# A change to a kernel

A Trainium2 kernel in raw Bass for eight cores. Each change is traced through the code before it is run; then its result is given, and at the end why.

## The inputs

From the reference program:

~~~python
kernel_name = 'mk_seq_preln_d1_jaxref_4096_05d227'
def setup_inputs(seed: int = 0):
    np.random.seed(seed)
    _w = jnp.asarray
    def _L0_attn_setup():
        import jax, jax.numpy as jnp
        import numpy as np
        DIM = 4096
        N_HEADS = 32
        HEAD_DIM = DIM // N_HEADS
        key = jax.random.key(seed)
        k0, k1, k2, k3, k4 = jax.random.split(key, 5)
        B, T = (2, 2048)
        x = jax.random.normal(k0, (B, T, DIM), dtype=jnp.float32)
        s = 1.0 / np.sqrt(DIM)
        wq = jax.random.normal(k1, (DIM, DIM), dtype=jnp.float32) * s
        wk = jax.random.normal(k2, (DIM, HEAD_DIM), dtype=jnp.float32) * s
        wv = jax.random.normal(k3, (DIM, HEAD_DIM), dtype=jnp.float32) * s
        wo = jax.random.normal(k4, (DIM, DIM), dtype=jnp.float32) * s
        return {'x': x, 'wq': wq, 'wk': wk, 'wv': wv, 'wo': wo}
    _L0_attn_in = _L0_attn_setup()
    def _L0_ffn_setup():
        import jax, jax.numpy as jnp
        import numpy as np
        B, S, D, O, E, R = (2, 4096, 4096, 4096, 8, 16)
        TOP_K = 2
        SCALING = 32.0 / 16.0
        key = jax.random.key(seed)
        k = jax.random.split(key, 6)
        x = jax.random.normal(k[0], (B, S, D), dtype=jnp.float32)
        W_base = jax.random.normal(k[1], (O, D), dtype=jnp.float32) * 0.02
        b_base = jax.random.normal(k[2], (O,), dtype=jnp.float32) * 0.02
        W_router = jax.random.normal(k[3], (E, D), dtype=jnp.float32) * 0.01
        lora_A = jax.random.normal(k[4], (E, R, D), dtype=jnp.float32) * (1.0 / np.sqrt(D))
        lora_B = jax.random.normal(k[5], (E, O, R), dtype=jnp.float32) * 0.02
        return {'x': x, 'W_base': W_base, 'b_base': b_base, 'W_router': W_router, 'lora_A': lora_A, 'lora_B': lora_B}
    _L0_ffn_in = _L0_ffn_setup()
    _d = {
        "L0_attn_x": _L0_attn_in["x"],
        "L0_attn_wq": _L0_attn_in["wq"],
        "L0_attn_wk": _L0_attn_in["wk"],
        "L0_attn_wv": _L0_attn_in["wv"],
        "L0_attn_wo": _L0_attn_in["wo"],
        "L0_ffn_W_base": _L0_ffn_in["W_base"],
        "L0_ffn_b_base": _L0_ffn_in["b_base"],
        "L0_ffn_W_router": _L0_ffn_in["W_router"],
        "L0_ffn_lora_A": _L0_ffn_in["lora_A"],
        "L0_ffn_lora_B": _L0_ffn_in["lora_B"],
    }
    _x0 = _d["L0_attn_x"]
    _d["L0_attn_x"] = jax.random.normal(jax.random.fold_in(jax.random.key(seed), 1), (1, 8192, 4096), dtype=_x0.dtype)
    del _x0
    return _d
~~~

## The kernel

This version passes the check below. Parts that the changes do not touch are left out, as marked.

~~~python
import contextlib
import numpy as np
import ml_dtypes
import concourse.bass as bass
import concourse.mybir as mybir
from concourse.bass_utils import run_bass_kernel_spmd
from concourse.alu_op_type import AluOpType as OP
F32 = mybir.dt.float32
BF16 = mybir.dt.bfloat16
AF = mybir.ActivationFunctionType
bf = ml_dtypes.bfloat16
D = 4096
# ... lines 13 to 15 left out
NEARLY = 8
NENT = 64
SCALE = 1.0 / float(np.sqrt(128.0))
# ... lines 19 to 26 left out
         + [(s, tt) for half in (LOW, HIGH) for s in (6, 7) for tt in half]
         + [(s, tt) for half in (LOW, HIGH) for s in (8, 9, 10) for tt in half]
         + [(s, tt) for s in range(11, 16) for tt in range(8)])
UNIT_OF = {u: n for n, u in enumerate(UNITS)}
FINAL_UNIT = [max(n for n, u in enumerate(UNITS) if u[0] == s) for s in range(16)]
QUARTER_UNIT = [UNIT_OF[(7, 3)] - 1 + (10 * k) // 16 for k in range(16)] + [
    UNIT_OF[(8, 0)] + (3 * k) // 4 for k in range(16)]
QUARTERS_AT = {n: [k for k in range(32) if QUARTER_UNIT[k] == n] for n in QUARTER_UNIT}
ROUTER_AT = {QUARTER_UNIT[4 * tt + 3] + 1: tt for tt in range(8)}
EXPERT_AT = {QUARTER_UNIT[4 * tt + 3] + 2: tt for tt in range(8)}
def n_batches(e):
    return e // 2 + 1
FIRST_BATCH = [sum(n_batches(x) for x in range(e)) for e in range(NENT + 1)]
NBATCH = FIRST_BATCH[NENT]
# ... lines 41 to 46 stand in the diff
        p -= NU
    return AT_POS.get(p)
def sums_of(e):
    n, first = (e + 1) // 4, FIRST_BATCH[e]
    parts = max(1, (n + 3) // 4)
    out = []
    for i in range(parts):
        size = n // parts + (i < n % parts)
        rest = (e + 1) % 4 if i == parts - 1 else 0
        out.append((e, first, size, rest >= 2, rest % 2 == 1))
        first += 2 * size
    return out
SUMS = [x for e in range(NENT) for x in sums_of(e)]
SUMS_BY = [sum(1 for x in SUMS if x[0] < e) for e in range(NENT + 1)]
def last_batch(k):
    e, first, size, pair, single = SUMS[k]
    return first + 2 * size + pair + single - 1
STEPS = [(k, i) for k in range(len(SUMS)) for i in range(1, max(SUMS[k][2], 1) + 1)]
def is_end(n):
    k, i = STEPS[n]
    return i == max(SUMS[k][2], 1)
END_STEP = {STEPS[n][0]: n for n in range(len(STEPS)) if is_end(n)}
STEP_OF = {}
for n, (k, i) in enumerate(STEPS):
    first = SUMS[k][1]
    reads = range(first + 2 * i if i > 1 else first, first + 2 * i + 2)
    for b in (range(first, last_batch(k) + 1) if is_end(n) else reads):
        STEP_OF.setdefault(b, n)
def sum_ticks():
    add, den, inv = [], [], []
    for n, (k, i) in enumerate(STEPS):
        e, first = SUMS[k][0], SUMS[k][1]
        if not is_end(n):
            add.append(first + 2 * i + 1)
            continue
        a = max(last_batch(k), den[SUMS[k - NRED][0]] if k >= NRED else 0)
        add.append(a)
        if k == SUMS_BY[e + 1] - 1:
            d = max(a + (6 if e >= 12 else 4), den[-1] + 1 if e else 0)
            den.append(d)
            inv.append((d, d + 1) if e >= 12 else (d, d))
    for b in range(NBATCH):
        old = before_in_slot(b)
        assert old is None or add[STEP_OF[old]] < b
    assert add == sorted(add)
    return add, den, inv
NRED = 4
ADD_TICK, DEN_TICK, INV_TICK = sum_ticks()
# ... lines 95 to 101 stand in the diff
        if b + 1 == FIRST_BATCH[e + 1]:
            copy.append(max(pv[b] - (e >= 12), INV_TICK[e - 1][1] if e else 0))
    assert all(pv[b] <= b + NU - 1 for b in range(NBATCH))
    return pv, copy
PV_TICK, COPY_TICK = weighted_ticks()
LAST_TICK = max(PV_TICK[-1], INV_TICK[-1][1], COPY_TICK[-1])
NBUF = 3
def buffer_uses():
    uses = []
    for tick in range(LAST_TICK + 1):
        if tick < NBATCH:
            uses.append(("scores", tick))
        uses += [("den", e) for e in range(NENT - 1) if DEN_TICK[e] == tick]
    buf = {u: n % NBUF for n, u in enumerate(uses)}
    before = {u: uses[n - NBUF] for n, u in enumerate(uses) if n >= NBUF}
    buf["den", NENT - 1] = 2
    before["den", NENT - 1] = [u for u in uses if buf[u] == 2][-1]
# ... lines 119 to 129 left out
def late_tick(tick):
    return NEARLY + (tick - WINDOW_0) // WINDOW, (tick - WINDOW_0) % WINDOW
HALVES = [(0, 0), (1, 0), (0, 1), (1, 1)] + [(ot, hh) for ot in range(2, 32) for hh in range(2)]
LAST_HALF = {ot: i for i, (ot, hh) in enumerate(HALVES)}
EARLY_QUARTER = {2 + (29 * j) // 16: j for j in range(4 * NEARLY)}
# ... lines 135 to 144 left out
        assert {u for u in at[:8 * k + 8] if u is not None} == set(range(8 * k + i + 1))
    return at
def build_nc():
    nc = bass.Bass("TRN2", target_bir_lowering=False)
    xown = nc.dram_tensor("xown", [1024, D], F32, kind="ExternalInput").ap()
    xt = nc.dram_tensor("xt", [NGROUP, 128, NCHUNK * 512], F32, kind="ExternalInput").ap()
    wqh = nc.dram_tensor("wqh", [32, 128, D], F32, kind="ExternalInput").ap()
    wkvh = nc.dram_tensor("wkvh", [128, NCHUNK * 256], F32, kind="ExternalInput").ap()
    woh = nc.dram_tensor("woh", [8, 128, NCHUNK * 512], F32, kind="ExternalInput").ap()
    wbh = nc.dram_tensor("wbh", [8, 128, NCHUNK * 512], F32, kind="ExternalInput").ap()
    bbase = nc.dram_tensor("bbase", [1, D], F32, kind="ExternalInput").ap()
    wra_in = nc.dram_tensor("wra", [128, NCHUNK * 136], F32, kind="ExternalInput").ap()
    bflat = nc.dram_tensor("bflat", [128, D], F32, kind="ExternalInput").ap()
# ... lines 158 to 163 stand in the diff
    held = contextlib.ExitStack()
    def left(stack, name, shape, dtype):
        return stack.enter_context(nc.sbuf_tensor(name, shape, dtype, side="left"))
    def right(stack, name, shape, dtype):
        return stack.enter_context(nc.sbuf_tensor(name, shape, dtype, side="right"))
    with held:
        ident = left(held, "identsb", [128, 128], BF16)
        masks = left(held, "masks", [128, 1024], BF16)
        accs = masks[:].bitcast(F32)
        diagneg, padneg = masks[:, 0:512], masks[:, 512:1024]
        ones = left(held, "ones", [128, 128], BF16)
        eps_t = left(held, "epst", [128, 1], F32)
        shift = left(held, "shift", [128, 1], F32)
        negS = left(held, "negS", [128, 2], F32)
        stats = left(held, "stats", [128, 48], F32)
        mvo = left(held, "mvo", [128, 16], F32)
        negmuo = left(held, "negmuo", [128, 8], F32)
        lnvo = left(held, "lnvo", [128, 8], F32)
        rstdo = left(held, "rstdo", [128, 8], F32)
        negmuro = left(held, "negmuro", [128, 8], F32)
        xnT = left(held, "xnT", [128, NCHUNK * 1024], BF16)
        KV = left(held, "KV", [128, 16384], BF16)
        qr = left(held, "qr", [128, 9 * 4096], BF16)
        pk = contextlib.ExitStack()
        kwork = right(pk, "kwork", [128, 5120], BF16)
        tsum = kwork[:, 0:2048]
        sqf, accx = kwork[:, 0:1024].bitcast(F32), kwork[:, 1024:2048].bitcast(F32)
# ... lines 191 to 196 stand in the diff
        xe1 = right(p2, "xe1", [128, 4096], BF16)
        p2.close()
        p3 = contextlib.ExitStack()
        uring = right(p3, "uring", [128, NU * 1024], BF16)
        red = [right(p3, f"red{i}", [128, 512], BF16) for i in range(NRED)]
        sinv = right(p3, "sinv", [128, 512], F32)
        praw = right(p3, "praw", [128, 512], F32)
        inv16 = right(p3, "inv16", [128, 16], F32)
        p3.close()
        pk.close()
        p4 = contextlib.ExitStack()
        xres = [right(p4, f"xres{i}", [128, 512], F32) for i in range(2)]
        xsum = [right(p4, f"xsum{i}", [128, 512], F32) for i in range(2)]
        x2q = [right(p4, f"x2q{i}", [128, 1024], F32) for i in range(2)]
        xn2q = [right(p4, f"xn2q{i}", [128, 1024], BF16) for i in range(2)]
        biasb = [right(p4, f"biasb{i}", [128, 512], F32) for i in range(2)] + [masks[:].bitcast(F32)]
        wra = right(p4, "wrasb", [128, NCHUNK * 136], BF16)
        h_wT = right(p4, "h_wT", [128, 1024], BF16)
        hw = right(p4, "hw", [128, 128], BF16)
        st2 = right(p4, "st2", [128, 8 * 48], F32)
        mv2 = right(p4, "mvn2", [128, 16], F32)
        negmu2 = right(p4, "negmu2", [128, 8], F32)
        rstd2 = right(p4, "rstdn2", [128, 8], F32)
        negmur2 = right(p4, "negmurn2", [128, 8], F32)
        lnv2 = right(p4, "lnvn2", [128, 8], F32)
        lg = right(p4, "lg", [128, 8], F32)
        m1 = right(p4, "m1", [128, 1], F32)
        negm1 = right(p4, "negm1", [128, 1], F32)
        ee = right(p4, "ee", [128, 8], F32)
        mask1 = right(p4, "mask1", [128, 8], F32)
        lg2 = right(p4, "lg2", [128, 8], F32)
        m2 = right(p4, "m2", [128, 1], F32)
        mask2 = right(p4, "mask2", [128, 8], F32)
        sel2 = right(p4, "sel2", [128, 8], F32)
        es = right(p4, "es", [128, 8], F32)
        ssum5 = right(p4, "ssum5", [128, 1], F32)
        srec = right(p4, "srec", [128, 1], F32)
        ww = right(p4, "ww", [128, 8], F32)
# ... lines 235 to 251 left out
        def u_t(b, n, at=0):
            s = (POS[b] % NU) * 1024 + at * 512
            return uring[:, s:s + n * 512]
# ... lines 255 to 267 left out
        def stat_bank(g):
            return esb if g < NEARLY else kvb
        def k_bank(g):
            return kps[g % 2] if g < NEARLY else kvb
        def v_bank(g):
            return vps[g % 2] if g < NEARLY else kvb
# ... lines 274 to 276 left out
        semstack = contextlib.ExitStack()
        def sem(name):
            return semstack.enter_context(nc.semaphore(f"sem_{name}"))
        with semstack:
            c_setup, g_const = sem("c_setup"), sem("g_const")
            c_xo = [sem(f"c_xo{i}") for i in range(4)]
            d_st, d_ag, d_nm, d_te = (sem(n) for n in ("d_st", "d_ag", "d_nm", "d_te"))
            a_lno, a_rso, a_nro, a_ap, a_te, p_tx = (
                sem(n) for n in ("a_lno", "a_rso", "a_nro", "a_ap", "a_te", "p_tx"))
            c_wkv, c_wkvl, p_S, a_S = sem("c_wkv"), sem("c_wkvl"), sem("p_S"), sem("a_S")
            c_wq = [sem(f"c_wq{i}") for i in range(2)]
            p_q, a_q = sem("p_q"), sem("a_q")
            c_xe = [sem(f"c_xe{i}") for i in range(2)]
# ... lines 290 to 295 stand in the diff
                sem(n) for n in ("p_k", "d_kr", "d_k", "p_v", "d_vr", "d_v", "p_vt", "a_vt"))
            p_sc, a_exp, p_pv, d_pv, d_t, d_red, p_den, d_rec, d_ri, d_rb, d_raw = (
                sem(n) for n in ("p_sc", "a_exp", "p_pv", "d_pv", "d_t", "d_red", "p_den", "d_rec", "d_ri", "d_rb", "d_raw"))
            c_w = [sem(f"c_w{i}") for i in range(3)]
            c_res = [sem(f"c_res{i}") for i in range(2)]
            c_sum = [sem(f"c_sum{i}") for i in range(2)]
            c_x2q = [sem(f"c_x2q{i}") for i in range(2)]
            c_wra, c_lb = sem("c_wra"), sem("c_lb")
            c_bias = [sem(f"c_bias{i}") for i in range(3)]
            p_y, d_y, d_bs, d_xb = sem("p_y"), sem("d_y"), sem("d_bs"), sem("d_xb")
            d_ag2, d_nm2, a_ln2, a_rs2, a_nr2, a_ap2 = (
                sem(n) for n in ("d_ag2", "d_nm2", "a_ln2", "a_rs2", "a_nr2", "a_ap2"))
            p_tx2, d_te2, p_r, a_lgx, d_rt, a_ee, d_hw, p_ht, a_ht = (
                sem(n) for n in ("p_tx2", "d_te2", "p_r", "a_lgx", "d_rt", "a_ee", "d_hw", "p_ht", "a_ht"))
# ... lines 310 to 312 left out
            def after_attention(e):
                e.wait_ge(p_pv, NBATCH)
                e.wait_ge(p_den, NENT)
                e.wait_ge(d_raw, NENT)
# ... lines 317 to 320 left out
            def pe(t):
# ... lines 322 to 340 left out
                def stat_part(g, part, xs):
                    t.wait_ge(d_sq, 8 * (g - NEARLY) + part + 1)
# ... lines 343 to 352 left out
                    if part == 7:
                        t.wait_ge(p_sq, 8 * (g - NEARLY) + 8)
                        t.nop().then_inc(p_st, 1)
                def mean(g):
                    if g >= NEARLY:
                        t.wait_ge(a_st, g - NEARLY + 1)
                        if g == NEARLY:
# ... lines 360 to 368 left out
                def mean_square(g):
                    if g >= NEARLY:
# ... lines 371 to 383 left out
                def early_quarter(j):
# ... lines 385 to 395 left out
                    if q == 3:
                        k.then_inc(p_k, 1)
# ... lines 398 to 436 left out
                def late_part(tick):
                    g, o = late_tick(tick)
                    if not NEARLY <= g < NGROUP:
                        return
                    if o in STAT_AT:
                        part = STAT_AT[o]
                        jq = 4 * (g - NEARLY) + part // 2
# ... lines 444 to 451 left out
                    if o in KEY_AT:
# ... lines 453 to 456 left out
                        jq = 4 * (g - NEARLY) + c // 8
                        ins = t.matmul(kvb, wkv_late(c, 0), xl[jq % NL][:, (c % 8) * 512:(c % 8 + 1) * 512],
                                       start=(c == 0), stop=(c == NCHUNK - 1))
                        if c == NCHUNK - 1:
                            ins.then_inc(p_k, 1)
                    if o in VALUE_AT:
# ... lines 463 to 465 left out
                        jq = 4 * (g - NEARLY) + c // 8
# ... lines 467 to 472 left out
                def free_buffer(what, n):
                    old = BEFORE.get((what, n))
                    if old is None:
                        return
                    if old[0] == "scores":
                        t.wait_ge(a_exp, old[1] + 1)
                    else:
                        t.wait_ge(d_rec, old[1] + 1)
                def scores(b):
                    e, tiles = BATCHES[b]
                    if b == 0:
                        t.wait_ge(a_q, 64)
                        t.wait_ge(c_mask, 32)
                    if b == 1:
# ... lines 487 to 499 stand in the diff
                            ins = t.matmul(to, ident[:], m[:], start=False, stop=m is masks[-1])
# ... lines 501 to 518 stand in the diff
                    ins.then_inc(p_den, 1)
                weighed, done = 0, 0
                for b in range(LAST_TICK + 1):
                    if b < NBATCH:
                        scores(b)
                    while weighed < NBATCH and PV_TICK[weighed] <= b:
                        weighted(weighed)
                        weighed += 1
                    while done < NENT - 1 and DEN_TICK[done] <= b:
                        denominators(done)
                        done += 1
                    if b < NBATCH:
                        late_part(b)
                assert weighed == NBATCH and done == NENT - 1
# ... lines 533 to 556 left out
                t.wait_ge(a_exp, NBATCH)
                for n, (s, tt) in enumerate(UNITS):
                    if n == 1:
                        denominators(NENT - 1)
# ... lines 561 to 581 left out
                    ins.then_inc(p_y, 1)
            def act(s):
# ... lines 584 to 601 left out
                    s.wait_ge(p_tx, n + 1)
                    s.copy(xnT3[:, 8 * q:8 * q + 8, tt * 128:(tt + 1) * 128],
                           ptx[n % 4].rearrange("p (c n) -> p c n", c=8)).then_inc(a_te, 1)
                def copy_query(hid):
                    ot, hh = HALVES[hid]
                    s.wait_ge(p_q, hid + 1)
                    s.copy(qr[:, 4096 + hh * 16384:4096 + (hh + 1) * 16384].rearrange(
                               "p (k h r) -> p k h r", k=32, h=32)[:, :, ot, :],
                           qps[hid % 2].rearrange("p (k r) -> p k r", k=32)).then_inc(a_q, 1)
                def early_squares(j, r):
                    if r == 0:
                        s.wait_ge(c_xe[j % 2], 16 * (j // 2 + 1))
                    if 8 * j + r >= 1:
                        s.wait_ge(d_as, 8 * j + r)
# ... lines 616 to 623 stand in the diff
                    s.copy(kB[:], kvb).then_inc(a_mu, 1)
                def inverse_std(g):
                    s.wait_ge(d_var, g + 1)
                    s.activation(kC[:], kC[:], AF.Ln, bias=eps_t[:], scale=1.0).then_inc(a_lnk, 1)
                    s.wait_ge(a_lnk, g + 1)
                    s.activation(kC[:], kC[:], AF.Exp, bias=0.0, scale=-0.5).then_inc(a_rsk, 1)
                def copy_values(g):
                    s.wait_ge(p_vt, g + 1)
                    s.copy(KV[:, 8192 + g * 512:8192 + (g + 1) * 512],
                           kvb.bitcast(BF16)[:, 0:512]).then_inc(a_vt, 1)
                own_norm(0)
                for tt in range(8):
                    if tt + 1 < 8:
                        own_norm(tt + 1)
# ... lines 638 to 648 left out
                        s.wait_ge(p_S, 1)
                        s.activation(negS[:], kvb[:, 0:2], AF.Identity, bias=0.0,
                                     scale=-1.0).then_inc(a_S, 1)
                    j = EARLY_QUARTER.get(hid - 1)
                    if j is not None and j % 4 == 3:
                        copy_mean(j // 4)
                        inverse_std(j // 4)
                    j = EARLY_QUARTER.get(hid - 3)
                    if j is not None and j % 4 == 3:
                        copy_values(j // 4)
                    if now is not None:
                        for r in range(4, 8):
                            early_squares(now, r)
# ... lines 662 to 672 stand in the diff
                    g, o = late_tick(tick)
                    if not NEARLY <= g < NGROUP:
                        return
                    if o == STAT_COPY_AT:
                        copy_stats(g)
                    if o == MEAN_COPY_AT:
                        copy_mean(g)
                    if o == INVERSE_AT:
                        inverse_std(g)
                    if o == VALUE_COPY_AT:
                        copy_values(g)
                for b in range(NBATCH):
                    exponentials(b)
# ... lines 686 to 738 left out
            def dve(v):
                after_setup(v)
                def own_stats(tt):
# ... lines 742 to 750 left out
                    v.tensor_scalar(negmuo[:, tt:tt + 1], mvo[:, 2 * tt:2 * tt + 1], -1.0, None,
                                    OP.mult).then_inc(d_nm, 1)
# ... lines 753 to 757 left out
                def early_sums(j, r):
                    g, q, k = j // 4, j % 4, 8 * j + r
                    x = xe[j % 2][:, r * 512:(r + 1) * 512]
                    first, last = q == 0 and r == 0, q == 3 and r == 7
# ... lines 762 to 767 left out
                    if first:
                        v.tensor_copy(accx, x).then_inc(d_ax, 1)
                    else:
                        v.tensor_tensor(kA if last else accx, accx, x, OP.add).then_inc(d_ax, 1)
# ... lines 772 to 774 left out
                    if first:
                        v.tensor_copy(accs, sqf).then_inc(d_as, 1)
                    else:
                        v.tensor_tensor(kC if last else accs, accs, sqf, OP.add).then_inc(d_as, 1)
                def squares(g, part, xs):
                    if 8 * (g - NEARLY) + part >= 1:
                        v.wait_ge(p_sq, 8 * (g - NEARLY) + part)
                    x = xs[:, (part % 2) * 2048:(part % 2 + 1) * 2048]
                    v.tensor_tensor(sq, x, x, OP.mult).then_inc(d_sq, 1)
                def variance(g):
                    v.wait_ge(a_mu, g + 1)
                    v.wait_ge(p_ex, g + 1)
                    v.tensor_tensor(kC[:], kB[:], kB[:], OP.mult).then_inc(d_mm, 1)
                    v.wait_ge(d_mm, g + 1)
                    v.tensor_tensor(kC[:], stat_bank(g), kC[:], OP.subtract).then_inc(d_var, 1)
                def scaled_mean(g):
# ... lines 791 to 808 stand in the diff
                        v.wait_ge(p_vt, g)
                    v.scalar_tensor_tensor(vT[:], kB[:], negS[:, 1:2], kA[:],
                                           OP.mult, OP.add).then_inc(d_v, 1)
                own_stats(0)
                own_stats(1)
                for tt in range(8):
                    if tt + 2 < 8:
                        own_stats(tt + 2)
                    own_copy(4 * tt + 1)
                    own_copy(4 * tt + 3)
                for hid in range(2, 64):
                    now = EARLY_QUARTER.get(hid)
                    if now is not None:
                        for r in range(4):
                            early_sums(now, r)
                    j = EARLY_QUARTER.get(hid - 1)
                    if j is not None and j % 4 == 3:
                        g = j // 4
                        variance(g)
                        scaled_mean(g)
                        keys(g)
                        values(g)
                    if now is not None:
                        for r in range(4, 8):
                            early_sums(now, r)
                folds = 0
# ... lines 835 to 843 stand in the diff
                    nonlocal folds
# ... lines 845 to 855 stand in the diff
                        x = tsum if size >= 2 else u_t(first, 4)
                        v.tensor_tensor(half, x[:, 0:1024], x[:, 1024:2048], OP.add).then_inc(d_t, 1)
                        folds += 1
                        v.wait_ge(d_t, folds)
                    if size and pair:
                        v.tensor_tensor(half, half, u_t(rest, 2), OP.add).then_inc(d_t, 1)
                        folds += 1
                        v.wait_ge(d_t, folds)
                    if not size and not pair:
                        v.tensor_copy(to, u_t(rest, 1)).then_inc(d_red, 1)
                    elif not single:
                        v.tensor_tensor(to, half[:, 0:512], half[:, 512:1024], OP.add).then_inc(d_red, 1)
                    else:
                        v.tensor_tensor(to, half[:, 0:512], half[:, 512:1024], OP.add).then_inc(d_t, 1)
# ... lines 870 to 884 stand in the diff
                                 sinv[:].rearrange("p (b j) -> p b j", b=16)[:, :, 0:1]).then_inc(d_ri, 1)
                def normalise(e):
                    tt, k8 = e // 8, e % 8
                    v.wait_ge(d_ri, e + 1)
                    v.transpose(sinv[:].rearrange("p (b j) -> p b j", b=16),
                                inv16[:].unsqueeze(2).to_broadcast([128, 16, 32])).then_inc(d_rb, 1)
                    v.wait_ge(d_rb, e + 1)
                    v.wait_ge(d_pv, e + 1)
                    v.tensor_tensor(raw3[:, tt, :].rearrange("p (h k r) -> p h k r", h=32, k=8)[:, :, k8, :],
                                    praw[:].rearrange("p (h r) -> p h r", h=32),
                                    sinv[:].rearrange("p (h r) -> p h r", h=32),
                                    OP.mult).then_inc(d_raw, 1)
                def late_part(tick):
                    g, o = late_tick(tick)
                    if not NEARLY <= g < NGROUP:
                        return
                    if o in SQUARES_AT:
                        part = SQUARES_AT[o]
                        jq = 4 * (g - NEARLY) + part // 2
                        v.wait_ge(c_xl[jq % NL], 16 * (jq // NL + 1))
                        squares(g, part, xl[jq % NL])
                    if o == VARIANCE_AT:
                        variance(g)
                    if o == SCALED_MEAN_AT:
                        scaled_mean(g)
                    if o == KEYS_AT:
                        keys(g)
# ... lines 912 to 918 stand in the diff
                        if inverted == normalised:
                            invert(inverted)
                            inverted += 1
                        if INV_TICK[normalised][1] > b:
                            break
                        if copied == normalised:
                            copy_weighted(copied)
                            copied += 1
                        normalise(normalised)
                        normalised += 1
                    while copied < NENT and COPY_TICK[copied] <= b:
                        copy_weighted(copied)
                        copied += 1
# ... lines 932 to 937 left out
                assert steps_done == len(STEPS) and normalised == NENT and copied == NENT
                def copy_quarter(n):
                    tt, q = n // 4, n % 4
                    v.wait_ge(p_tx2, n + 1)
                    if q == 0:
                        v.wait_ge(p_y, UNIT_OF[(7, tt)] + 1)
                    v.tensor_copy(qr[:, tt * 4096 + q * 1024:tt * 4096 + (q + 1) * 1024],
                                  ptq[n % 2]).then_inc(d_te2, 1)
                def route(tt):
# ... lines 947 to 952 left out
                    v.tensor_scalar(negm1[:], m1[:], -1.0, None, OP.mult).then_inc(d_rt, 1)
                    v.wait_ge(d_rt, r0 + 2)
                    v.tensor_scalar(mask1[:], lg[:], m1[:], None, OP.is_equal).then_inc(d_rt, 1)
                    v.wait_ge(d_rt, r0 + 3)
                    v.scalar_tensor_tensor(lg2[:], mask1[:], -1e30, lg[:], OP.mult,
                                           OP.add).then_inc(d_rt, 1)
# ... lines 959 to 961 left out
                    v.tensor_scalar(mask2[:], lg2[:], m2[:], None, OP.is_equal).then_inc(d_rt, 1)
# ... lines 963 to 974 left out
                    v.tensor_scalar(ww[:], es[:], srec[:], 2.0, OP.mult, OP.mult).then_inc(d_rt, 1)
# ... lines 976 to 979 left out
                    v.tensor_tensor(hw[:].rearrange("p (e r) -> p e r", e=8),
                                    pr[:, 8:136].rearrange("p (e r) -> p e r", e=8),
                                    ww[:].unsqueeze(2).to_broadcast([128, 8, 16]),
                                    OP.mult).then_inc(d_hw, 1)
                after_attention(v)
                for n, (s, tt) in enumerate(UNITS):
                    for k in QUARTERS_AT.get(n, ()):
                        copy_quarter(k)
                    if n in ROUTER_AT:
                        route(ROUTER_AT[n])
                    v.wait_ge(c_res[n % 2], 16 * (n // 2 + 1))
                    if s >= 8:
                        v.wait_ge(c_bias[s % 3], 16 * ((s - 8) // 3 + 1))
# ... lines 993 to 1003 stand in the diff
                        v.wait_ge(d_y, n + 1)
                        v.bn_stats(st2[:, tt * 48 + s * 6:tt * 48 + (s + 1) * 6],
                                   xsum[n % 2][:]).then_inc(d_bs, 1)
                    if s == 7:
                        v.wait_ge(d_bs, n + 1)
                        v.bn_aggr(mv2[:, 2 * tt:2 * tt + 2],
                                  st2[:, tt * 48:(tt + 1) * 48]).then_inc(d_ag2, 1)
                        v.wait_ge(d_ag2, tt + 1)
                        v.tensor_scalar(negmu2[:, tt:tt + 1], mv2[:, 2 * tt:2 * tt + 1], -1.0, None,
                                        OP.mult).then_inc(d_nm2, 1)
            def pool(g):
                g.memset(ones[:], 1.0).then_inc(g_const, 1)
                g.memset(eps_t[:], EPS).then_inc(g_const, 1)
# ... lines 1017 to 1037 left out
                def load_late(jq):
                    if jq >= NL:
                        g.wait_ge(p_vq, jq - NL + 1)
                    g.dma_start(xl[jq % NL],
                                xt[NEARLY + jq // 4][:, (jq % 4) * 4096:(jq % 4 + 1) * 4096]).then_inc(
# ... lines 1043 to 1061 left out
                for hid in range(2, 64):
# ... lines 1063 to 1066 left out
                    if j is not None and j + 2 < 4 * NEARLY:
# ... lines 1068 to 1072 left out
                for jq in range(2, 4 * (NGROUP - NEARLY)):
                    load_late(jq)
                g.wait_ge(p_vq, 4 * (NGROUP - NEARLY))
# ... lines 1076 to 1084 left out
                for n in range(3, 16):
                    g.wait_ge(p_y, FINAL_UNIT[n - 3] + 1)
# ... lines 1087 to 1090 left out
            def sp(s):
                s.dma_start(ident[:], ident_in).then_inc(c_setup, 16)
                for tt in range(8):
                    if tt >= 4:
                        s.wait_ge(a_ap, tt - 3)
                    s.dma_start(xst[tt % 4], xown[tt * 128:(tt + 1) * 128, :]).then_inc(c_xo[tt % 4], 16)
                def load_residual(n):
                    s_, tt = UNITS[n]
                    if n >= 2:
                        s.wait_ge(d_y, n - 1)
                    if s_ < 8:
                        src = xown[tt * 128:(tt + 1) * 128, s_ * 512:(s_ + 1) * 512]
                    else:
                        stored(s, s_ - 8, tt)
                        src = x2scr[tt * 128:(tt + 1) * 128, (s_ - 8) * 512:(s_ - 7) * 512]
                    s.dma_start(xres[n % 2][:], src).then_inc(c_res[n % 2], 16)
# ... lines 1107 to 1112 stand in the diff
                load_residual(0)
                load_residual(1)
                for n, (s_, tt) in enumerate(UNITS):
                    s.wait_ge(d_y, n + 1)
                    dst = x2scr if s_ < 8 else out_d
                    s.dma_start(dst[tt * 128:(tt + 1) * 128, (s_ % 8) * 512:(s_ % 8 + 1) * 512],
                                xsum[n % 2][:]).then_inc(c_sum[n % 2], 16)
                    if n + 2 < 128:
                        load_residual(n + 2)
                s.wait_ge(c_sum[0], 1024)
                s.wait_ge(c_sum[1], 1024)
            with nc.Block() as block:
                @block.tensor
                def _(t):
# ... lines 1127 to 1141 left out
def kernel(L0_attn_x, L0_attn_wq, L0_attn_wk, L0_attn_wv, L0_attn_wo,
           L0_ffn_W_base, L0_ffn_b_base, L0_ffn_W_router, L0_ffn_lora_A,
           L0_ffn_lora_B):
    x = np.ascontiguousarray(np.asarray(L0_attn_x, dtype=np.float32).reshape(T, D))
    wq = np.asarray(L0_attn_wq, dtype=np.float32)
    wk = np.asarray(L0_attn_wk, dtype=np.float32)
    wv = np.asarray(L0_attn_wv, dtype=np.float32)
    wo = np.asarray(L0_attn_wo, dtype=np.float32)
    wb = np.asarray(L0_ffn_W_base, dtype=np.float32)
    bb = np.asarray(L0_ffn_b_base, dtype=np.float32)
    wr = np.asarray(L0_ffn_W_router, dtype=np.float32)
    la_ = np.asarray(L0_ffn_lora_A, dtype=np.float32)
    lb = np.asarray(L0_ffn_lora_B, dtype=np.float32)
    def slices(w, width):
        n = w.shape[1] // width
        return np.ascontiguousarray(
            w.reshape(NCHUNK, 128, n, width).transpose(2, 1, 0, 3).reshape(n, 128, NCHUNK * width))
    wqh = slices(wq, 128)
    woh = slices(wo, 512)
    wbh = slices(wb.T, 512)
    wkvh = slices(np.concatenate([wk, wv], axis=1), 256)[0]
    wra = slices(np.concatenate([wr, la_.reshape(128, D)], axis=0).T, 136)[0]
    bbase = np.ascontiguousarray(bb[None, :])
    bflat = np.ascontiguousarray(lb.transpose(0, 2, 1).reshape(128, D))
# ... lines 1166 to 1171 stand in the diff
    if not _NC_CACHE:
        _NC_CACHE.append(build_nc())
    nc = _NC_CACHE[0]
    xu = x.reshape(512, 16, D)
    in_maps = []
    for i in range(8):
        xp = np.zeros((512, 16, D), np.float32)
        for p, u in enumerate(core_layout(i)):
            if u is not None:
                xp[p] = xu[u]
# ... lines 1182 to 1188 stand in the diff
        })
    res = run_bass_kernel_spmd(nc, in_maps, core_ids=list(range(8)))
    out = np.empty((64, 8, 16, D), np.float32)
    for i in range(8):
        out[:, i] = np.asarray(res.results[i]["out"]).reshape(64, 16, D)
    return out.reshape(1, T, D)
~~~

## The check

Each version is built for the chip and then run in the instruction-level simulator with its race detector on. The run must end, and the outputs must be finite and agree with the reference within bounds. A version can fail by a data race, a semaphore race, a deadlock, NaN or inf, wrong values, a read of memory that it has not written, or a refusal by the build. The simulator fills memory that was never written with NaN and refuses most reads of bytes that still belong to an earlier tile.

## Change 1, to the kernel above

~~~diff
--- before.py
+++ after.py
@@ -41,6 +41,11 @@
 BATCHES = [(e, [j for j in (2 * b, 2 * b + 1) if j <= e]) for e in range(NENT) for b in range(n_batches(e))]
 POS = [sum(2 * ((n_batches(x) + 1) // 2) for x in range(e)) + i for e in range(NENT) for i in range(n_batches(e))]
 AT_POS = {p: b for b, p in enumerate(POS)}
+MASKED_FROM = 12
+FIRSTS = {FIRST_BATCH[e]: e for e in range(MASKED_FROM, NENT)}
+LASTS = {FIRST_BATCH[e + 1] - 1: e for e in range(MASKED_FROM, NENT)}
+def masks_by(b):
+    return sum(1 for x in FIRSTS if x <= b) + sum(1 for x in LASTS if x <= b)
 def before_in_slot(b):
     p = POS[b] - NU
     while p >= 0 and p not in AT_POS:
@@ -95,7 +100,7 @@
 def weighted_ticks():
     pv, copy = [], []
     for b, (e, tiles) in enumerate(BATCHES):
-        t = b + 3
+        t = b + 3 + (b in LASTS)
         if b == FIRST_BATCH[e] and e >= 1:
             t = max(t, copy[e - 1] + (4 if e >= 12 else 2))
         pv.append(max(t, pv[-1] if b else 0))
@@ -158,6 +163,8 @@
     ident_in = nc.dram_tensor("identc", [128, 128], BF16, kind="ExternalInput").ap()
     diag_in = nc.dram_tensor("diagc", [128, 512], BF16, kind="ExternalInput").ap()
     pad_in = nc.dram_tensor("padc", [128, 512], BF16, kind="ExternalInput").ap()
+    keep_in = nc.dram_tensor("keepc", [128, 16], BF16, kind="ExternalInput").ap()
+    real_in = nc.dram_tensor("realc", [128, 1], F32, kind="ExternalInput").ap()
     sel_in = nc.dram_tensor("selc", [128, 256], F32, kind="ExternalInput").ap()
     out_d = nc.dram_tensor("out", [1024, D], F32, kind="ExternalOutput").ap()
     x2scr = nc.dram_tensor("x2scr", [1024, D], F32).ap()
@@ -191,6 +198,8 @@
         kA, kB, kC = (kwork[:, 2048 + i * 1024:3072 + i * 1024].bitcast(F32) for i in range(3))
         sel = right(pk, "selsb", [128, 256], F32)
         mean_w = sel[:, 0:128]
+        keep = right(pk, "keep", [128, 16], BF16)
+        real = right(pk, "real", [128, 1], F32)
         vT = right(pk, "vT", [128, 512], BF16)
         p2 = contextlib.ExitStack()
         wq = [right(p2, f"wq{i}", [128, D], BF16) for i in range(2)]
@@ -290,6 +299,7 @@
             c_xl = [sem(f"c_xl{i}") for i in range(NL)]
             d_sq, p_sq, p_eq, p_vq = sem("d_sq"), sem("p_sq"), sem("p_eq"), sem("p_vq")
             a_sqf, d_as, d_ax, c_mask, c_sel = (sem(n) for n in ("a_sqf", "d_as", "d_ax", "c_mask", "c_sel"))
+            c_keep, d_mk = sem("c_keep"), sem("d_mk")
             p_st, a_st, p_mu, a_mu, p_ex = (sem(n) for n in ("p_st", "a_st", "p_mu", "a_mu", "p_ex"))
             d_mm, d_var, a_lnk, a_rsk, d_mr = (sem(n) for n in ("d_mm", "d_var", "a_lnk", "a_rsk", "d_mr"))
             p_k, d_kr, d_k, p_v, d_vr, d_v, p_vt, a_vt = (
@@ -487,13 +497,13 @@
                         t.wait_ge(d_k, NEARLY)
                     if b == 2:
                         t.wait_ge(d_v, NEARLY)
+                    free_buffer("scores", b)
                     if e % 4 == 0 and e in tiles:
                         t.wait_ge(d_k, e // 4 + 1)
                         t.wait_ge(a_vt, e // 4 + 1)
-                    free_buffer("scores", b)
                     for i, j in enumerate(tiles):
                         to = big[BUF["scores", b]][:, i * 512:(i + 1) * 512]
-                        masks = [m for m, on in ((padneg, j == 0), (diagneg, j == e)) if on]
+                        masks = [m for m, on in ((padneg, j == 0), (diagneg, j == e)) if on and e < MASKED_FROM]
                         ins = t.matmul(to, key_tile(j), qr[:, 4096 + e * 512:4096 + (e + 1) * 512],
                                        start=True, stop=not masks)
                         for m in masks:
@@ -501,18 +511,20 @@
                     ins.then_inc(p_sc, 1)
                 def weighted(b):
                     e, tiles = BATCHES[b]
+                    t.wait_ge(a_exp, b + 1)
+                    if b in FIRSTS or b in LASTS:
+                        t.wait_ge(d_mk, masks_by(b))
+                    if b == FIRST_BATCH[e] and e >= 1:
+                        t.wait_ge(d_pv, e)
                     if b == 0:
                         t.wait_ge(d_v, NEARLY)
-                    if b == FIRST_BATCH[e] and e >= 1:
-                        t.wait_ge(d_pv, e)
-                    t.wait_ge(a_exp, b + 1)
                     for i, j in enumerate(tiles):
                         ins = t.matmul(ppv, value_tile(j), u_t(b, 1, i),
                                        start=(j == 0), stop=(j == e))
                     ins.then_inc(p_pv, 1)
                 def denominators(e):
+                    t.wait_ge(d_red, END_STEP[SUMS_BY[e + 1] - 1] + 1)
                     free_buffer("den", e)
-                    t.wait_ge(d_red, END_STEP[SUMS_BY[e + 1] - 1] + 1)
                     for k in range(SUMS_BY[e], SUMS_BY[e + 1]):
                         ins = t.matmul(big[BUF["den", e]][:, 0:512], ones[:], red[k % NRED][:],
                                        start=(k == SUMS_BY[e]), stop=(k == SUMS_BY[e + 1] - 1))
@@ -616,8 +628,8 @@
                     s.activation(sqf, xe[j % 2][:, r * 512:(r + 1) * 512], AF.Square,
                                  bias=0.0, scale=1.0).then_inc(a_sqf, 1)
                 def copy_stats(g):
+                    s.wait_ge(p_st, g - NEARLY + 1)
                     s.wait_ge(d_v, g)
-                    s.wait_ge(p_st, g - NEARLY + 1)
                     s.copy(kA[:], stat_bank(g)).then_inc(a_st, 1)
                 def copy_mean(g):
                     s.wait_ge(p_mu, g + 1)
@@ -662,11 +674,11 @@
                 def exponentials(b):
                     e, tiles = BATCHES[b]
                     n = len(tiles) * 512
+                    s.wait_ge(p_sc, b + 1)
                     old = before_in_slot(b)
                     if old is not None:
                         s.wait_ge(p_pv, old + 1)
                         s.wait_ge(d_red, STEP_OF[old] + 1)
-                    s.wait_ge(p_sc, b + 1)
                     s.activation(u_t(b, len(tiles)), big[BUF["scores", b]][:, 0:n], AF.Exp, bias=shift[:],
                                  scale=SCALE).then_inc(a_exp, 1)
                 def late_part(tick):
@@ -791,18 +803,18 @@
                     v.wait_ge(a_rsk, g + 1)
                     v.tensor_tensor(kB[:], kB[:], kC[:], OP.mult).then_inc(d_mr, 1)
                 def keys(g):
+                    v.wait_ge(p_k, g + 1)
                     v.wait_ge(d_mr, g + 1)
-                    v.wait_ge(p_k, g + 1)
                     v.tensor_tensor(kA[:], k_bank(g), kC[:], OP.mult).then_inc(d_kr, 1)
                     v.wait_ge(d_kr, g + 1)
                     v.scalar_tensor_tensor(KV[:, g * 512:(g + 1) * 512], kB[:], negS[:, 0:1], kA[:],
                                            OP.mult, OP.add).then_inc(d_k, 1)
                 def values(g):
-                    v.wait_ge(d_k, g + 1)
                     if g < NEARLY:
                         v.wait_ge(p_v, g + 1)
                     else:
                         v.wait_ge(p_vq, 4 * (g - NEARLY) + 4)
+                    v.wait_ge(d_k, g + 1)
                     v.tensor_tensor(kA[:], v_bank(g), kC[:], OP.mult).then_inc(d_vr, 1)
                     v.wait_ge(d_vr, g + 1)
                     if g >= 1:
@@ -835,9 +847,11 @@
                 def add_quad(n):
                     k, i = STEPS[n]
                     first = SUMS[k][1]
+                    v.wait_ge(a_exp, first + 2 * i + 2)
+                    if SUMS[k][0] >= MASKED_FROM:
+                        v.wait_ge(d_mk, masks_by(first + 2 * i + 1))
                     if n >= 1:
                         v.wait_ge(d_red, n)
-                    v.wait_ge(a_exp, first + 2 * i + 2)
                     x = u_t(first, 4) if i == 1 else tsum
                     v.tensor_tensor(tsum, x, u_t(first + 2 * i, 4), OP.add).then_inc(d_red, 1)
                 def end_sum(n):
@@ -845,11 +859,13 @@
                     k = STEPS[n][0]
                     e, first, size, pair, single = SUMS[k]
                     rest = first + 2 * size
+                    v.wait_ge(a_exp, last_batch(k) + 1)
+                    if e >= MASKED_FROM:
+                        v.wait_ge(d_mk, masks_by(last_batch(k)))
+                    if n >= 1:
+                        v.wait_ge(d_red, n)
                     if k >= NRED:
                         v.wait_ge(p_den, SUMS[k - NRED][0] + 1)
-                    if n >= 1:
-                        v.wait_ge(d_red, n)
-                    v.wait_ge(a_exp, last_batch(k) + 1)
                     to = red[k % NRED][:]
                     half = tsum[:, 0:1024] if size else u_t(rest, 2)
                     if size:
@@ -870,15 +886,23 @@
                         folds += 1
                         v.wait_ge(d_t, folds)
                         v.tensor_tensor(to, to, u_t(rest + pair, 1), OP.add).then_inc(d_red, 1)
+                def drop_pads(b):
+                    v.wait_ge(a_exp, b + 1)
+                    v.tensor_scalar(u_t(b, 1), u_t(b, 1), real[:, 0:1], None, OP.mult).then_inc(d_mk, 1)
+                def drop_later_keys(b):
+                    u = u_t(b, 1, len(BATCHES[b][1]) - 1)[96:128, :].rearrange("p (h r) -> p h r", h=32)
+                    v.wait_ge(a_exp, b + 1)
+                    v.tensor_tensor(u, u, keep[96:128, :].unsqueeze(1).to_broadcast([32, 32, 16]),
+                                    OP.min).then_inc(d_mk, 1)
                 def copy_weighted(e):
+                    v.wait_ge(p_pv, FIRST_BATCH[e + 1])
                     if e >= 1:
                         v.wait_ge(d_raw, e)
-                    v.wait_ge(p_pv, FIRST_BATCH[e + 1])
                     v.tensor_copy(praw[:], ppv).then_inc(d_pv, 1)
                 def invert(e):
+                    v.wait_ge(p_den, e + 1)
                     if e >= 1:
                         v.wait_ge(d_raw, e)
-                    v.wait_ge(p_den, e + 1)
                     v.transpose(sinv[:], big[BUF["den", e]][:, 0:512]).then_inc(d_rec, 1)
                     v.wait_ge(d_rec, e + 1)
                     v.reciprocal(inv16[:].unsqueeze(2),
@@ -912,7 +936,12 @@
                     if o == VALUES_AT:
                         values(g)
                 steps_done, inverted, normalised, copied = 0, 0, 0, 0
+                v.wait_ge(c_keep, 32)
                 for b in range(LAST_TICK + 1):
+                    if b in FIRSTS:
+                        drop_pads(b)
+                    if b in LASTS:
+                        drop_later_keys(b)
                     if b < NBATCH:
                         late_part(b)
                     while normalised < NENT and INV_TICK[normalised][0] <= b:
@@ -993,11 +1022,11 @@
                         v.tensor_tensor(xres[n % 2][:], xres[n % 2][:], biasb[s % 3][:],
                                         OP.add).then_inc(d_xb, 1)
                         v.wait_ge(d_xb, n - 63)
+                    v.wait_ge(p_y, n + 1)
                     if n >= 2:
                         v.wait_ge(c_sum[n % 2], 16 * (n // 2))
                     if 2 <= n < 66:
                         v.wait_ge(d_bs, n - 1)
-                    v.wait_ge(p_y, n + 1)
                     v.tensor_tensor(xsum[n % 2][:], yps[n % NB], xres[n % 2][:],
                                     OP.add).then_inc(d_y, 1)
                     if s < 8:
@@ -1107,6 +1136,8 @@
                 s.wait_ge(d_as, 32 * NEARLY)
                 s.dma_start(diagneg[:], diag_in).then_inc(c_mask, 16)
                 s.dma_start(padneg[:], pad_in).then_inc(c_mask, 16)
+                s.dma_start(keep[:], keep_in).then_inc(c_keep, 16)
+                s.dma_start(real[:], real_in).then_inc(c_keep, 16)
                 s.wait_ge(p_ex, NEARLY)
                 s.dma_start(sel[:], sel_in).then_inc(c_sel, 16)
                 after_attention(s)
@@ -1166,6 +1197,7 @@
     ident = np.eye(128, dtype=bf)
     key, col = np.arange(128)[:, None], np.arange(512)[None, :]
     diag = np.ascontiguousarray(np.where(key - 112 > col % 16, MASKED, 0.0).astype(bf))
+    keep = np.ascontiguousarray(np.where(key - 112 > col[:, :16], 0.0, 3e38).astype(bf))
     sel = np.zeros((128, 256), np.float32)
     sel[[0, 32], 0:128] = 1.0 / D
     sel[[64, 96], 128:256] = 1.0 / D
@@ -1182,7 +1214,9 @@
         xt = np.ascontiguousarray(
             xp.reshape(NGROUP, 512, NCHUNK, 128).transpose(0, 3, 2, 1).reshape(NGROUP, 128, NCHUNK * 512))
         pad = np.where((key >= 16 * i) & (key < 112), MASKED, 0.0) + 0.0 * col
+        real = np.ascontiguousarray(np.where((key >= 16 * i) & (key < 112), 0.0, 1.0).astype(np.float32))
         in_maps.append({
+            "keepc": keep, "realc": real,
             "xown": np.ascontiguousarray(xu[i::8].reshape(1024, D)), "xt": xt, "wqh": wqh, "wkvh": wkvh,
             "woh": woh, "wbh": wbh, "bbase": bbase, "wra": wra, "bflat": bflat, "identc": ident,
             "diagc": diag, "padc": np.ascontiguousarray(pad.astype(bf)), "selc": sel,
~~~

### Trace

1. The diff, in order.
   - `MASKED_FROM`, `FIRSTS`, `LASTS`, `masks_by`: tables for entries 12 to 63.
   - `weighted_ticks`: last batches get one tick more.
   - DRAM inputs `keepc` [128,16] BF16 and `realc` [128,1] F32, with SBUF tensors `keep` and `real` in `pk`.
   - Semaphores `c_keep` and `d_mk`.
   - `scores`: mask matmuls only for e < 12; the wait order changes.
   - `weighted`, `denominators`, `copy_stats`, `exponentials`, `keys`, `values`, `copy_weighted`, `invert` and the unit loop: waits reordered. `weighted` also gains `d_mk`.
   - `add_quad`, `end_sum`: `d_mk` waits added.
   - `drop_pads`, `drop_later_keys`: DVE writes into `uring`, called at the top of each tick.
   - SP: two more DMAs. Host: the two arrays.

2. Arithmetic of the masks. The old diagonal mask hit `key - 112 > col % 16` on tile j == e. `keep` is 0 where `key - 112 > col[:, :16]` and 3e38 elsewhere. The view `"p (h r) -> p h r", h=32` gives r = 16, so r equals col % 16. Rows 0 to 95 were never masked, because key - 112 is negative there; starting at 96 loses nothing. 3e38 is finite in bf16. The pad mask hit tile 0 on rows 16i to 111; `real` is 0 on exactly those rows, and tile 0 is index 0 of an entry's first batch, which `u_t(b, 1)` addresses. The last batch holds tile e at index `len - 1`. Both denominators and values read the same masked bytes.

3. Could unmasked scores give inf, so that inf times 0 is NaN? Pad rows are zero inputs. Variance is then 0, Ln takes `eps_t`, and the key is finite, in fact 0. The unmasked diagonal keys are ordinary tokens, scored at the same scale as the others. The min form also maps a large value to 0. No NaN arises.

4. Operand legality. `drop_later_keys` has two SBUF inputs and an output all starting at partition 96, over 32 partitions, so the different-quadrant hang that the Trainium skill gives on its VectorE page does not apply. `real[:, 0:1]` is an fp32 [P,1] scalar starting at 0, as does the tile. Output and input are the identical pattern, so the split of a 2-port mode does no harm. Nothing touches PSUM. Shapes: [32,32,16] on all three operands.

5. Who writes `keep` and `real`? SP issues both DMAs after `d_as` 32*NEARLY; each adds 16 to `c_keep`; DVE waits 32, which is the full sum of both. DVE finishes `d_as` in its early loop before that wait, so no cycle. The bytes are new in `pk`, beside `sel`. After `pk.close()` the p4 tensors may take these bytes, but `after_attention` waits `p_pv` NBATCH, and the last `weighted` waits for the last `d_mk`.

6. `d_mk` counts. Entry 12 has 7 batches; FIRST_BATCH[12] = 1+1+2+2+3+3+4+4+5+5+6+6 = 42, and its last is 48. DVE at tick 42 raises it to 1, at tick 48 to 2, at 49 (entry 13's first) to 3. `masks_by(42)=1`, `masks_by(48)=2`, `masks_by(49)=3`. At the end it is 2*52 = 104. One engine increments, in FIFO order, so no other increment meets a wait early.

7. Readers of masked slots. `weighted(b)` waits `d_mk` for first and last batches; middle batches keep `a_exp`. `add_quad` for sum k waits `masks_by(first + 2*i + 1)`, at tick first + 2i + 1; the drops up to that tick stand at its top, so they are issued before. `end_sum` waits `masks_by(last_batch(k))` at a tick not below `last_batch(k)`. The call lines of the sums are left out; the tick tables bind them. Reuse of a slot: `exponentials` waits `p_pv` old and `d_red`, both after the drop.

8. Does the later PV tick break the assert `pv[b] <= b + NU - 1`? For last batch L of entry ≥ 12: pv[L] = L+4, copy = L+3, pv[L+1] = max(L+4, L+7) = L+7, a lag of 6; pv[L+2] = L+7, lag 5. The assert needs NU ≥ 7. The line defining NU is left out. Below 12 the largest lag is 5 (pv[4] = 9, pv[6] = 11), so the old code shows only NU ≥ 6. Wide `u_t(first, 4)` reads with even POS call for an even NU, so 8 is compatible.

9. Space, with NU taken as 8. xnT 65536, KV 32768, qr 73728, kwork 10240, masks 2048, ident and ones 512, small tensors 400, sel and vT 2048: 187280 bytes. Adding 36 gives 187316. p3 is 16384 + 4096 + 2048 + 2048 + 64 = 24640, total 211956 against about 208 KiB. It fits among printed tensors; the p2 side has 24576. NU = 8 is the largest even value that fits.

10. Deadlock by the new DVE wait. At tick b DVE waits exp(b), so it needs scores(b) and the old slot's PV. With NU = 8 and at most one hole in 8 positions for entries ≥ 12, old ≤ b-7, and PV(old) lies at PE tick ≤ b-1. PE at tick b needs only drops of batches ≤ b-3. DVE's copy at L+3 waits for `weighted(L)` at PE tick L+4, after scores(L+4), whose buffer needs exp(L+2) at most; no denominator falls between, since den(e-1) is at L_{e-1}+6 at most, which is < L, and den(e) at L+6. The next entry's first PV at L+7 waits for that copy. The late-window constants are left out; PE's late part follows scores of its own tick, so a same-tick DVE wait closes no cycle.

11. Reordered waits. Each moved line in `scores`, `weighted`, `denominators`, `keys`, `values`, `copy_weighted`, `invert`, `copy_stats` and the unit loop still precedes the same instruction; none is lost. In `scores`, `stop=not masks` becomes true for e ≥ 12, so each such group ends in its one matmul.

12. Weighing. No fault follows from the printed lines. The riskiest new access is the in-place DVE write of an exp tile against PE's read, closed by `t.wait_ge(d_mk, masks_by(b))` in `weighted`. The remaining doubt is NU against the assert, and unseen late offsets. The forecast is a pass.

Verdict before the run: it passes the check (chance of passing: 86 in 100).

### Result

The version passed the check. It also gave the right result on a Trainium2 chip.

## Why change 1 passed

A near version failed with a data race:

~~~text
RaceCondition: Single-core race (core 0)
READ(uring) without proper synchronization with prior op WRITE(uring) which is DVE instruction #812, but this READ is only synchronized with DVE instructions through #810.
Prior Instruction I-23859 : DVE TensorTensor out=[dt.bfloat16@uring_set+794112:[[8192, 32], [1, 512]]] in=[dt.bfloat16@uring_set+794112:[[8192, 32], [1, 512]], dt.bfloat16@keep_set+1536:[[16, 32], [0, 32], [1, 16]]] op=AluOpType.min  update:S[sem_d_mk]++1
[cut]
~~~

From that version to this one:

~~~diff
--- before.py
+++ after.py
@@ -850,5 +850,5 @@
                     v.wait_ge(a_exp, first + 2 * i + 2)
                     if SUMS[k][0] >= MASKED_FROM:
-                        v.wait_ge(d_mk, masks_by(first))
+                        v.wait_ge(d_mk, masks_by(first + 2 * i + 1))
                     if n >= 1:
                         v.wait_ge(d_red, n)
~~~

The easiest place to break was the DVE sum that reads an exp tile just after the same engine rewrites it in place. The line that keeps it right is `v.wait_ge(d_mk, masks_by(first + 2 * i + 1))` in `add_quad`.

An `add_quad` step reads batches up to `first + 2 * i + 1`. In entry 15 (16 tiles, one sum of size 4) the step with i = 3 reads `first + 6` and `first + 7`, and the latter is the entry's last batch, rewritten by `drop_later_keys`. There `masks_by(first)` is 7, while the needed count is 8; the near version waited only for the pad drop.

The message names the write as a DVE `min` on `uring` with row stride 8192 elements, so NU is 8. Its offset 794112 is 96 × 8192 + 7680: partition 96, slot 7, second tile. Entry 15 starts at position 72, so its last batch, position 79, lies there. The reader is cut; since only the wait in `add_quad` differs, it is an `add_quad` step. The offset also fits later entries such as 19 (position 119), so entry 15 is named as the first that can race.

The deciding rule is the message's, that the read must be synchronized with the earlier write. The Trainium skill's VectorE page likewise says the drain does not make a same-engine read after a write safe. The near version on a chip: not run.

The trace in hindsight. Step 7 decided it: it ties `add_quad` to the mask count of the last batch it reads and `weighted` to its own count. It does not work out that entry 15 is the first from `MASKED_FROM` on whose last `add_quad` step reaches the last batch, and step 12 ranks PE's read first, though the near failure lies in the DVE sum.

One claim of step 8 is false: that the old code shows only NU ≥ 6. In the old tables `copy[11]` is 44 and entry 12 adds 4, so pv[42] = 48, a lag of 6, and the old assert already called for NU ≥ 7. 

Steps 8 and 9 took NU = 8 with its line left out; the message's stride of 8192 confirms it, giving the assert of step 8 room (lag 6 against 7). Step 7 rested on left-out call lines, step 10 on left-out late offsets; the pass settles that neither stops the simulator, and the chip run gave the right result.

To carry over. When masking moves from PSUM accumulation to an in-place rewrite of a tile, check that every reader, including sums on the same engine, waits for the count of the last rewrite among the batches it reads. Test an entry whose final quad includes its last batch.
